# A change to a kernel

A Trainium2 kernel in raw Bass. Each change is traced through the code before it is run; then its result is given, and at the end why.

## The inputs

The reference program's inputs, by name, type and shape:

~~~text
x: float32 [16, 128, 128]
cond_1024: float32 [16, 128]
fside_BxSx3_0: float32 [16, 128, 3]
L0_cond_norm1_w: float32 [128]
L0_cond_qkv_w: float32 [384, 128]
L0_cond_q_norm_w: float32 [8]
L0_cond_k_norm_w: float32 [8]
L0_cond_proj_w: float32 [128, 128]
L0_cond_proj_b: float32 [128]
L0_cond_norm2_w: float32 [128]
L0_cond_w1: float32 [341, 128]
L0_cond_w3: float32 [341, 128]
L0_cond_w2: float32 [128, 341]
L0_cond_ada_w: float32 [768, 128]
L0_cond_ada_b: float32 [768]
L1_cond_norm_g: float32 [128]
L1_cond_norm_b: float32 [128]
L1_cond_Wq: float32 [128, 128]
L1_cond_bq: float32 [128]
L1_cond_Wk: float32 [128, 128]
L1_cond_bk: float32 [128]
L1_cond_Wv: float32 [128, 128]
L1_cond_bv: float32 [128]
L1_cond_emb_W: float32 [128, 256]
L1_cond_emb_b: float32 [256]
L1_cond_sn_g: float32 [128]
L1_cond_sn_b: float32 [128]
L1_cond_out_W: float32 [128, 128]
L1_cond_out_b: float32 [128]
~~~

## The kernel

This version passes the check below. Parts that the changes do not touch are left out, as marked.

~~~python
import math
import numpy as np
import concourse.bass as bass
from concourse import mybir
from concourse.alu_op_type import AluOpType as ALU
from contextlib import ExitStack
F32 = mybir.dt.float32
BF16 = mybir.dt.bfloat16
I32 = mybir.dt.int32
ACT = mybir.ActivationFunctionType
X_AXIS = mybir.AxisListType.X
B, T, D = 16, 128, 128
H = 16
DH = D // H
ROPE = DH // 6 * 6
# ... lines 16 to 20 left out
U = B // UNIT
EARLY = B // 2
EARLY_U = EARLY // UNIT
NG = 4
GRP = B // NG
SLOT = 64
HPC = 4
NC = H // HPC
PAIRS = H // 2
# ... lines 30 to 36 stand in the diff
TWO_PI_C = 2 * math.pi - TWO_PI_A - TWO_PI_B
PI_BELOW = 3.1415925
A1, S1, G1, GB1, A2, S2, G2, A3, S3, GATE, GO, NMOD = range(12)
R_ADA, R_N1, R_PB, R_N2, R_NG, R_NB, R_BK, R_EB, R_SG, R_SB, R_OB, NROW = 0, 6, 7, 8, 9, 10, 11, 12, 14, 15, 16, 17
FIRST_ROWS = 7
HEAD_B = 4
TBL = 4 * DH
LEAD = 5
POOL_NORMS = HEAD_B - LEAD
def is_seq(b):
    return not isinstance(b, int) or 0 <= b < B
def wait(eng, sem, value):
    if not isinstance(value, int) or value > 0:
        eng.wait_ge(sem, value)
# ... lines 51 to 59 left out
def steps(eng, body, next_body=None):
    pipeline(eng, body, 3, B - LEAD, B - 2, -LEAD)
    for t in (B - 2, B - 1, B):
        if next_body is not None:
            next_body(t - B, (t - B) % 2)
        body(t, t % 2)
def at(t, k):
    return isinstance(t, int) and t == k
def before(t, k):
    return isinstance(t, int) and t < k
def is_unit(u):
    return not isinstance(u, int) or 0 <= u < U
def units(eng, body, lead, start=None):
    pipeline(eng, body, 2, U - lead, U, -lead if start is None else start)
def dit_then_linear_attention(nc, x, cond, pos, norm1_w, qkv_w, q_norm_w, k_norm_w, proj_w, proj_b,
# ... lines 75 to 77 left out
    with ctx:
        def sb(name, shape, dt=F32):
            return ctx.enter_context(nc.sbuf_tensor(name, shape, dt))
        def sem(name):
            return ctx.enter_context(nc.semaphore(name))
# ... lines 83 to 93 left out
        qkw = sb("qkw", [128, 2, DH])
# ... lines 95 to 126 left out
        big = sb("big", [128, B, D])
        ms = sb("ms", [128, B])
        ry = sb("ry", [128, B])
        rt = sb("rt", [128, B])
        rstd_x = sb("rstd_x", [128, B])
        xs = [sb(f"xs{p}", [128, D]) for p in range(2)]
        hT = [sb(f"hT{p}", [128, T]) for p in range(2)]
        qk = [sb(f"qk{p}", [128, 2 * H, DH]) for p in range(2)]
        qk2 = [sb(f"qk2{p}", [128, 2 * H, DH]) for p in range(2)]
# ... lines 136 to 143 stand in the diff
        parts = [sb(f"parts{p}", [128, 2, H, SLOT], BF16) for p in range(2)]
        qT = [sb(f"qT{p}", [128, PAIRS, T], BF16) for p in range(2)]
        kT = [sb(f"kT{p}", [128, PAIRS, 2, T], BF16) for p in range(2)]
        nmax = [sb(f"nmax{p}", [128, H]) for p in range(2)]
        mparts = sb("mparts", [128, 128], BF16)
        mT = [sb(f"mT{p}", [128, T], BF16) for p in range(2)]
        probs = [sb(f"probs{c}", [128, HPC, T]) for c in range(NC)]
        vall = sb("vall", [128, B, D])
        vpad = [sb(f"vpad{p}", [128, H, VW]) for p in range(2)]
        oT4 = sb("oT4", [128, NC * T])
        rsum = sb("rsum", [128, H])
        o = sb("o", [128, H, DH])
# ... lines 156 to 160 left out
        rstd1 = sb("rstd1", [128, B])
# ... lines 162 to 169 left out
        mean2 = sb("mean2", [128, B])
        rstd2 = sb("rstd2", [128, B])
# ... lines 172 to 179 left out
        qs = two("qs", UNIT, H, DH)
        qe = two("qe", UNIT, H, DH)
        qsum = sb("qsum", [128, UNIT, H])
        qrec = two("qrec", UNIT, H)
        qx = two("qx", UNIT, H, DH)
# ... lines 185 to 187 left out
        mean3 = sb("mean3", [128, B])
        rstd3 = sb("rstd3", [128, B])
# ... lines 190 to 200 left out
        ld_proj = sem("ld_proj")
        ld_qkv = sem("ld_qkv")
        ld_pos = sem("ld_pos")
        ld_rest = sem("ld_rest")
        consts = sem("consts")
        padded = sem("padded")
        seeded = sem("seeded")
        stored = sem("stored")
        pt = sem("pt")
# ... lines 210 to 215 stand in the diff
        s_qkv = sem("s_qkv")
        s_sq = sem("s_sq")
# ... lines 218 to 224 stand in the diff
        s_st = sem("s_st")
        s_st0 = sem("s_st0")
        s_st1 = sem("s_st1")
        s_s = sem("s_s")
        s_max = sem("s_max")
        s_mh = sem("s_mh")
        s_mp = sem("s_mp")
        s_mTp = sem("s_mTp")
        s_mT = sem("s_mT")
# ... lines 234 to 255 left out
        b_hT = sem("b_hT")
        b_rstd = sem("b_rstd")
        b_late = sem("b_late")
# ... lines 259 to 261 left out
        b_xsT = sem("b_xsT")
# ... lines 263 to 284 left out
        c_rstd = sem("c_rstd")
        c_late = sem("c_late")
        c_xc = sem("c_xc")
        c_xs = sem("c_xs")
        c_xsT = sem("c_xsT")
        c_y = sem("c_y")
        c_yp = sem("c_yp")
        d_hT = sem("d_hT")
        d_hg = sem("d_hg")
        d_hgT = sem("d_hgT")
        d_hs = sem("d_hs")
        d_op = sem("d_op")
        d_rstd = sem("d_rstd")
        d_late = sem("d_late")
        d_th = sem("d_th")
# ... lines 300 to 326 stand in the diff
            return t_[:, :, :].rearrange("p u t -> p (u t)")
        def column(u, j, col):
# ... lines 329 to 334 stand in the diff
                    if not is_unit(u):
                        return
                    wait(g, used, u - 1)
                    x_ = src[:, pair(u), :]
                    if mean is not None:
                        q.tensor_tensor(xs_[:, :, :], x_, mean[:, pair(u)].unsqueeze(2).to_broadcast([128, UNIT, D]),
                                        ALU.subtract).then_inc(centred, 1)
                        g.wait_ge(centred, u + 1)
                        x_ = xs_[:, :, :]
# ... lines 344 to 361 stand in the diff
                if mean is None:
                    q.tensor_tensor(r_, me, me, ALU.mult)
                    q.tensor_tensor(y_, mo, mo, ALU.mult)
                else:
                    q.tensor_tensor(mean[:, cols], me, mo, ALU.add)
# ... lines 367 to 402 stand in the diff
                    u = t + 1
                    g.wait_ge(c_qmax, u + 1)
                    wait(g, c_qe, u - 1)
                    q.tensor_tensor(qs[p1][:, :, :, :], qvb[p1][:, :, 0:D].rearrange("p u (h d) -> p u h d", d=DH),
                                    qmax[p1][:, :, :].unsqueeze(3).to_broadcast([128, UNIT, H, DH]), ALU.subtract).then_inc(c_qs, 1)
                if is_unit(t):
                    g.wait_ge(c_qrec, t + 1)
                    wait(g, c_qxTp, t - 1)
                    q.tensor_tensor(qx[p][:, :, :, :], qe[p][:, :, :, :],
# ... lines 412 to 426 stand in the diff
        def blocks_scalar(a, start=None):
            q = nc.scalar
            def modulated(u, p, sm, src):
                for j in range(UNIT):
                    last = q.activation(hT2[p][:, j, :], src[:, j * T:(j + 1) * T], ACT.Identity,
                                        bias=column(u, j, S2 if sm is b_hT else S3), scale=column(u, j, A2 if sm is b_hT else A3))
                last.then_inc(sm, 1)
            def b_step(t, p):
                def tanh(c):
# ... lines 436 to 440 left out
                if is_unit(t + 2):
                    a.wait_ge(b_xsT, t + 3)
# ... lines 443 to 448 left out
            if start is None:
                return b_step
            units(a, b_step, 2, start)
            def c_step(t, p):
# ... lines 453 to 477 left out
                if is_unit(t + 3):
                    u = t + 3
                    a.wait_ge(c_xsT, u + 1)
# ... lines 481 to 485 left out
            def d_step(t, p):
# ... lines 487 to 492 left out
                    wait(a, d_hs, t + 1)
                if is_unit(t + 1):
                    a.wait_ge(d_hT, t + 2)
                    q.activation(th[p1][:, :], flat(hT2[p1]), ACT.Tanh, scale=0.5).then_inc(d_th, 1)
                if is_unit(t):
                    for j in range(UNIT):
                        last = q.activation(hg[p][:, j, :], bank[2 + p][:, j * T:(j + 1) * T], ACT.Identity,
                                            bias=column(t, j, GO), scale=column(t, j, GATE))
                    last.then_inc(d_hg, 1)
# ... lines 502 to 514 stand in the diff
            me, mo, de, do = bn[:, late, 1], bn[:, late, 4], bn[:, late, 2], bn[:, late, 5]
            m_, r_, y_ = ms[:, late], rt[:, late], ry[:, late]
            def late_rms():
                v.wait_ge(s_bn, B)
                q.tensor_tensor(r_, me, me, ALU.mult)
                q.tensor_tensor(y_, mo, mo, ALU.mult)
                q.tensor_tensor(m_, de, do, ALU.add).then_inc(b_late, 1)
                v.wait_ge(b_late, 1)
                q.tensor_tensor(r_, r_, y_, ALU.add)
# ... lines 524 to 532 stand in the diff
                v.wait_ge(sm, 1)
                q.tensor_scalar(mean[:, late], mean[:, late], 0.5, None, ALU.mult)
                q.tensor_scalar(m_, m_, 1.0 / D, EPS1, ALU.mult, ALU.add)
# ... lines 536 to 543 stand in the diff
                last.then_inc(sm, 1)
            def b_step(t, p):
                def gate(c):
                    u = t + 1
                    if is_unit(u):
                        v.wait_ge(b_th, FC * u + c + 1)
                        q.scalar_tensor_tensor(yg[c][:, :], th[c][:, :], 1.0, bank[GU_BANK[c]][:, 0:UNIT * T], ALU.add,
                                               ALU.mult).then_inc(b_y, 1)
                def gated(c):
                    u = t + 1
                    if is_unit(u):
                        v.wait_ge(b_y, FC * u + c + 1)
                        wait(v, b_fm, u)
                        q.tensor_tensor(ff[c][:, :], bank[GU_BANK[c]][:, UNIT * T:], yg[c][:, :], ALU.mult).then_inc(b_ff, 1)
                if is_unit(t):
                    v.wait_ge(b_fm, t + 1)
                    wait(v, b_fgT, t)
                    q.tensor_tensor(fg[:, :, :], bank[F_BANK][:, 0:UNIT * T].rearrange("p (u t) -> p u t", t=T),
                                    mods[:, pair(t), G2:G2 + 1].to_broadcast([128, UNIT, T]), ALU.mult).then_inc(b_fg, 1)
                gate(0)
# ... lines 564 to 571 stand in the diff
                    q.tensor_tensor(x2[:, pair(t), :], bank[FT_BANK][:, 0:UNIT * D].rearrange("p (u f) -> p u f", f=D),
                                    x1[:, pair(t), :], ALU.add).then_inc(b_x2, 1)
                    v.wait_ge(b_x2, t + 1)
                gated(2)
                if is_unit(t):
                    moments(t, lambda j: x2[:, bass.ds(t * UNIT + j, 1), :].rearrange("p a f -> p (a f)"), b_bn)
            if start is None:
                return b_step
# ... lines 580 to 592 stand in the diff
                    v.wait_ge(c_ctx, t + 1)
                    v.wait_ge(c_krec, t + 1)
                    wait(v, c_yp, t - 1)
                    for j in range(UNIT):
                        last = q.scalar_tensor_tensor(cx[p][:, j, :], bank[5][:, j * D:(j + 1) * D], krec[p][:, j:j + 1],
                                                      blocks[:, :], ALU.mult, ALU.mult)
                    last.then_inc(c_cx, 1)
                if is_unit(t - 1):
                    y_moments(t - 1)
# ... lines 602 to 611 left out
                if is_unit(t + 2):
                    u = t + 2
                    v.wait_ge(c_qvb, u + 1)
                    q.tensor_reduce(qmax[p][:, :, :], qvb[p][:, :, 0:D].rearrange("p u (h d) -> p u h d", d=DH),
# ... lines 616 to 627 left out
                if is_unit(t + 2):
                    u = t + 2
                    v.wait_ge(c_km, u + 1)
                    wait(v, c_kx, u - 1)
                    q.tensor_scalar(knb[p][:, :], kmax[:, :], bias_k[:, 0:1], bias_k[:, 0:1], ALU.subtract, ALU.add).then_inc(c_nb, 1)
            units(v, c_step, 3)
            v.wait_ge(c_y, U)
            y_moments(U - 1)
            v.wait_ge(c_bn, U)
# ... lines 637 to 643 stand in the diff
                    wait(v, d_op, u - 1)
                    q.scalar_tensor_tensor(hs[p1][:, :], th[p1][:, :], 1.0, flat(hT2[p1]), ALU.add, ALU.mult).then_inc(d_hs, 1)
                if is_unit(t):
                    v.wait_ge(d_hgT, t + 1)
                    q.tensor_tensor(res[:, pair(t), :], bank[4 + p][:, 0:UNIT * D].rearrange("p (u f) -> p u f", f=D),
                                    x2[:, pair(t), :], ALU.add).then_inc(s_res, 1)
            units(v, d_step, 2)
        def blocks_tensor(e, start=None):
# ... lines 652 to 656 left out
            def b_step(t, p):
                def hidden(c):
                    u = t + 1
                    if is_unit(u):
                        if c == 0:
                            e.wait_ge(b_hT, u + 1)
                            if at(u, 0):
# ... lines 664 to 669 left out
                def back(c):
                    if is_unit(t):
                        e.wait_ge(b_ff, FC * t + c + 1)
                        if c == 0:
                            wait(e, b_fg, t)
                            if at(t, 0):
# ... lines 676 to 681 left out
                if is_unit(t + 2):
                    e.wait_ge(b_xs, t + 3)
                    wait(e, b_hT, t + 2)
                    turned(bank[X_BANK], lambda j: xs2[p][:, j, :], b_xsT)
# ... lines 686 to 693 left out
            if start is None:
                return b_step
            units(e, b_step, 2, start)
            def c_step(t, p):
# ... lines 698 to 713 left out
                if is_unit(t + 3):
# ... lines 715 to 717 left out
                    turned(bank[0], lambda j: xs2[p1][:, j, :], c_xsT)
# ... lines 719 to 738 left out
            e.wait_ge(b_x2, U)
# ... lines 740 to 755 left out
            e.wait_ge(c_y, U)
            units(e, d_step, 3)
        @block.sync
        def _(sp):
# ... lines 760 to 784 left out
        def _(g):
            q = nc.gpsimd
            q.memset(ident[:, :], 0.0).then_inc(consts, 1)
            g.wait_ge(consts, 1)
            q.affine_select(out=ident[:, :], in_=ident[:, :], compare_op=ALU.not_equal, fill=1.0, base=0,
                            pattern=[[-1, 128]], channel_multiplier=1).then_inc(consts, 1)
            q.memset(w1_n[:, FC - 1, :], 0.0).then_inc(padded, 1)
            q.memset(w3_n[:, FC - 1, :], 0.0).then_inc(padded, 1)
            q.memset(w2_n[:, FFN:], 0.0).then_inc(padded, 1)
            q.memset(identb[:, :], 0.0)
# ... lines 795 to 801 stand in the diff
            bl = blocks[:, :].rearrange("p (a b) -> p a b", b=DH)
            q.affine_select(out=bl, in_=bl, compare_op=ALU.is_ge, fill=0.0, base=0,
                            pattern=[[-DH, H], [0, DH]], channel_multiplier=1).then_inc(consts, 1)
            g.wait_ge(consts, 4)
            q.affine_select(out=bl, in_=bl, compare_op=ALU.is_ge, fill=0.0, base=DH - 1,
                            pattern=[[DH, H], [0, DH]], channel_multiplier=-1).then_inc(consts, 1)
            g.wait_ge(ld_pos, 48)
            for s in range(2):
                own, other = s * DH, 2 * DH + s * DH
                q.tensor_copy(rope[:, :, own + ROPE:own + DH],
                              qkw[:, s:s + 1, ROPE:DH].to_broadcast([128, B, DH - ROPE])).then_inc(pv_g, 1)
                q.memset(rope[:, :, other + ROPE:other + DH], 0.0).then_inc(pv_g, 1)
            g.wait_ge(pv_a, A_SIN)
            q.tensor_scalar(nsin[:, :, :], sincos[:, 0, :, :], -1.0, 1.0, ALU.mult, ALU.mult).then_inc(pv_g, 1)
            g.wait_ge(pv_g, 5)
            for s in range(2):
                for e in range(2):
                    own, other = s * DH, 2 * DH + s * DH
                    w_e = qkw[:, s:s + 1, e:ROPE:2].to_broadcast([128, B, AXES])
                    w_o = qkw[:, s:s + 1, 1 - e:ROPE:2].to_broadcast([128, B, AXES])
# ... lines 822 to 827 stand in the diff
                    if at(t, POOL_NORMS):
                        g.wait_ge(s_xs, b)
                    wait(g, s_xsT, b - 1)
                    q.tensor_tensor(xs[1 - p][:, :], xin[:, bass.ds(b, 1), :].rearrange("p a f -> p (a f)"),
                                    rstd_x[:, bass.ds(b, 1)].to_broadcast([128, D]), ALU.mult).then_inc(s_xs, 1)
            for k in range(2):
                g.wait_ge(consts, 5 + k)
                q.affine_select(out=sel[:, :, :], in_=sel[:, :, :], compare_op=ALU.not_equal, fill=1.0,
# ... lines 836 to 842 stand in the diff
                    return
                wait(g, s_parts, PARTS * (b - 2) + PARTS)
                g.wait_ge(s_qk, b + 1)
                f4 = rope[:, bass.ds(b, 1), :].rearrange("p a (u s d) -> p (a u) s d", u=2, s=2)
                qk4 = qk[p][:, :, :].rearrange("p (s h) d -> p s h d", s=2)
                rot4 = rot[p][:, :, :].rearrange("p (s h) d -> p s h d", s=2)
                pa4 = partner[:, :, :].rearrange("p (s h) d -> p s h d", s=2)
                q.tensor_tensor(rot4, qk4, f4[:, 0, :, :].unsqueeze(2).to_broadcast([128, 2, H, DH]), ALU.mult)
                for e in range(2):
                    last = q.tensor_tensor(pa4[:, :, :, e::2], qk4[:, :, :, 1 - e:ROPE:2],
                                           f4[:, 1, :, e:ROPE:2].unsqueeze(2).to_broadcast([128, 2, H, AXES]), ALU.mult)
                last.then_inc(s_rot, 1)
# ... lines 855 to 870 stand in the diff
            g.wait_ge(pv_g, 13)
            steps(g, step)
            blocks_gpsimd(g)
        @block.scalar
        def _(a):
            q = nc.scalar
            a.dma_start(ada_n[:, :, :], ada_w.rearrange("(c p) f -> p c f", p=128)).then_inc(ld_ada, 16)
            rows = slice(0, HEAD_B)
            a.dma_start(xin[:, rows, :], x[rows, :, :].rearrange("b t f -> t b f")).then_inc(ld_head, 16)
# ... lines 880 to 882 left out
            rows = slice(HEAD_B, B)
            a.dma_start(xin[:, rows, :], x[rows, :, :].rearrange("b t f -> t b f")).then_inc(ld_x, 16)
            a.dma_start(proj_n[:, :], proj_w).then_inc(ld_proj, 16)
            a.wait_ge(ld_head, 16)
            q.activation(big[:, 0:HEAD_B, :], xin[:, 0:HEAD_B, :], ACT.Square).then_inc(pv_a, 1)
            a.wait_ge(pv_v, V_ANG)
# ... lines 889 to 893 left out
            q.activation(big[:, HEAD_B:, :], xin[:, HEAD_B:, :], ACT.Square).then_inc(pv_a, 1)
            def prepare_weights():
                a.wait_ge(pv_v, V_COND)
# ... lines 897 to 906 left out
            a.wait_ge(pv_v, V_MOD)
            def step(t, p):
                q1, q0 = (p + 1) % 2, p
# ... lines 910 to 915 left out
                def stacked(k):
# ... lines 917 to 920 left out
                    js = slice(PAIRS // 2, PAIRS)
# ... lines 922 to 929 left out
                def high(s):
# ... lines 931 to 933 left out
                    if s == 0:
                        a.wait_ge(s_rot, ROT * b + ROT)
                        wait(a, s_st, 2 * (b - 2) + 2)
                    slots = parts[q1][:, s, :, :].rearrange("p h (k d) -> p h k d", d=DH)[:, :, 2 * s:2 * s + 3, :]
                    last = q.activation(slots, rot[q1][:, s * H:(s + 1) * H, :].unsqueeze(2).to_broadcast([128, H, 3, DH]), ACT.Copy)
                    if s == 1:
                        last.then_inc(s_hi, 1)
                if is_seq(t):
                    a.wait_ge(s_mTp, t + 1)
                    wait(a, s_e, NC * (t - 2) + NC)
                    q.activation(mT[q0][:, :], bank[E_BANK[0]][:, 0:T // 2].bitcast(BF16), ACT.Copy).then_inc(s_mT, 1)
# ... lines 945 to 948 left out
                if is_seq(t + 4):
                    b = t + 4
                    q.activation(hT[q0][:, :], bank[W_BANK][:, 0:T], ACT.Identity,
# ... lines 952 to 962 left out
                if is_seq(t + 4):
                    b = t + 4
                    a.wait_ge(s_qkv, b + 1)
                    wait(a, s_ss, SEED * (b - 2) + 1)
                    q.activation(qk2[q0][:, :, :].rearrange("p h d -> p (h d)"), bank[W_BANK][:, 0:2 * D], ACT.Square).then_inc(s_sq, 1)
                if is_seq(t + 4):
                    b = t + 4
                    wait(a, s_rot, ROT * (b - 2) + 1)
                    q.activation(qk[q0][:, :, :].rearrange("p h d -> p (h d)"), bank[W_BANK][:, 0:2 * D], ACT.Copy).then_inc(s_qk, 1)
# ... lines 972 to 992 left out
            def step_with_preparation(t, p):
                step(t, p)
                if at(t, -4):
                    prepare_weights()
                if at(t, 0):
                    a.wait_ge(pv_v, V_MODS)
# ... lines 999 to 1001 left out
        def _(v):
            q = nc.vector
            n = 0
            def count(ins):
                nonlocal n
                n += 1
                ins.then_inc(pv_v, 1)
            def did(ins):
                count(ins)
                v.wait_ge(pv_v, n)
# ... lines 1012 to 1017 left out
            for p in range(2):
                q.memset(vpad[p][:, :, DH:DH + 1], 1.0).then_inc(seeded, 1)
# ... lines 1020 to 1022 left out
            assert n == V_COND
# ... lines 1024 to 1026 left out
            assert n == V_ADA
            v.wait_ge(ld_pos, 48)
            r0, r1 = ang[:, 0, :], ang[:, 1, :]
            did(q.tensor_scalar(turns[:, :], posn[:, :], 1.0 / (2 * math.pi), ROUND, ALU.mult, ALU.add))
            did(q.tensor_scalar(turns[:, :], turns[:, :], -ROUND, None, ALU.add))
            did(q.scalar_tensor_tensor(r0, turns[:, :], -TWO_PI_A, posn[:, :], ALU.mult, ALU.add))
            did(q.scalar_tensor_tensor(r0, turns[:, :], -TWO_PI_B, r0, ALU.mult, ALU.add))
            did(q.scalar_tensor_tensor(r0, turns[:, :], -TWO_PI_C, r0, ALU.mult, ALU.add))
            did(q.scalar_tensor_tensor(r1, r0, -1.0, r0, ALU.mult, ALU.max))
            did(q.tensor_scalar(r1, r1, -1.0, math.pi / 2, ALU.mult, ALU.add))
            did(q.tensor_scalar(r0, r0, PI_BELOW, -PI_BELOW, ALU.min, ALU.max))
            assert n == V_ANG
            v.wait_ge(pt, P_MOD)
            did(q.tensor_tensor(modr[:, 0:2, :], bank[4][:, 0:2 * B].rearrange("p (c b) -> p c b", b=B),
                                par[:, R_ADA:R_ADA + 2].unsqueeze(2).to_broadcast([128, 2, B]), ALU.add))
# ... lines 1042 to 1059 stand in the diff
                did(q.tensor_tensor(modr[:, 2:6, :], bank[0][:, 2 * B:6 * B].rearrange("p (c b) -> p c b", b=B),
                                    par[:, R_ADA + 2:R_ADA + 6].unsqueeze(2).to_broadcast([128, 4, B]), ALU.add))
                count(q.tensor_copy(mods[:, :, G1], modr[:, 2, :]))
                count(q.tensor_scalar(mods[:, :, GB1], modr[:, 2, :], par[:, R_PB:R_PB + 1], None, ALU.mult))
                count(q.tensor_scalar(mods[:, :, A2], modr[:, 4, :], 1.0, par[:, R_N2:R_N2 + 1], ALU.add, ALU.mult))
                count(q.tensor_copy(mods[:, :, S2], modr[:, 3, :]))
                count(q.tensor_copy(mods[:, :, G2], modr[:, 5, :]))
                count(q.tensor_copy(mods[:, :, GATE], condT[:, :]))
                count(q.tensor_scalar(mods[:, :, GO], condT[:, :], par[:, R_OB:R_OB + 1], None, ALU.mult))
                assert n == V_MODS
            def style():
                v.wait_ge(pv_a, A_TANH)
                did(q.scalar_tensor_tensor(csilu[:, :], ctanh[:, :], 1.0, condT[:, :], ALU.add, ALU.mult))
                did(q.tensor_scalar(csilu[:, :], csilu[:, :], 0.5, None, ALU.mult))
# ... lines 1074 to 1076 left out
                assert n == V_LIN
            def biases():
# ... lines 1079 to 1081 left out
                did(q.tensor_tensor(embr[:, :, :], bank[3][:, 3 * D:3 * D + 2 * B].rearrange("p (c b) -> p c b", b=B),
                                    par[:, R_EB:R_EB + 2].unsqueeze(2).to_broadcast([128, 2, B]), ALU.add))
                count(q.tensor_scalar(mods[:, :, A3], embr[:, 0, :], 1.0, par[:, R_SG:R_SG + 1], ALU.add, ALU.mult))
                did(q.tensor_scalar(mods[:, :, S3], embr[:, 0, :], 1.0, par[:, R_SB:R_SB + 1], ALU.add, ALU.mult))
                did(q.tensor_tensor(mods[:, :, S3], mods[:, :, S3], embr[:, 1, :], ALU.add))
                assert n == V_DONE
            def step(t, p):
                q0, q1 = p, (p + 1) % 2
# ... lines 1090 to 1098 left out
                def cut(k):
# ... lines 1100 to 1102 left out
                    both = parts[q0][:, :, :, :].rearrange("p s h (k d) -> p (s h) k d", d=DH)
                    pq = parts[q0][:, 0, :, :].rearrange("p h (k d) -> p h k d", d=DH)
                    pk = parts[q0][:, 1, :, :].rearrange("p h (k d) -> p h k d", d=DH)
                    if k == 0:
                        v.wait_ge(s_hi, b + 1)
                        q.tensor_tensor(rest[:, :, :], rot[q0][:, :, :], both[:, :, 2, :], ALU.subtract).then_inc(s_parts, 1)
                    if k == 1:
                        v.wait_ge(s_parts, PARTS * b + 1)
                        q.tensor_copy(both[:, :, 5, :], rest[:, :, :]).then_inc(s_parts, 1)
                    if k == 2:
                        v.wait_ge(s_parts, PARTS * b + 2)
                        q.tensor_tensor(pq[:, :, 4, :], rest[:, 0:H, :], pq[:, :, 5, :], ALU.subtract).then_inc(s_parts, 1)
                        q.tensor_tensor(pk[:, :, 1, :], rest[:, H:, :], pk[:, :, 5, :], ALU.subtract).then_inc(s_parts, 1)
                        q.tensor_copy(pq[:, :, 3, :], pq[:, :, 5, :]).then_inc(s_parts, 1)
                        q.tensor_copy(pk[:, :, 0, :], pk[:, :, 5, :]).then_inc(s_parts, 1)
                def seed(k):
                    b = t + 4
                    if not is_seq(b):
# ... lines 1121 to 1139 stand in the diff
                    v.wait_ge(s_vall, b + 1)
                    wait(v, s_o, NC * (b - 2) + NC)
                    q.tensor_scalar(vpad[q0][:, :, 0:DH], vall[:, bass.ds(b, 1), :].rearrange("p a (h d) -> p (a h) d", d=DH),
                                    1.0, None, ALU.mult).then_inc(s_vpad, 1)
                if is_seq(t - 1):
                    b = t - 1
                    v.wait_ge(s_oq, b + 1)
                    oq = bank[O_BANK][:, :].rearrange("p (h w) -> p h w", w=VW)
                    q.reciprocal(rsum[:, :], oq[:, :, DH:DH + 1].rearrange("p h a -> p (h a)")).then_inc(s_rec, 1)
                cut(1)
                if is_seq(t - 1):
                    b = t - 1
                    v.wait_ge(s_rec, b + 1)
                    wait(v, s_oTp, b)
                    q.tensor_tensor(o[:, :, :], bank[O_BANK][:, :].rearrange("p (h w) -> p h w", w=VW)[:, :, 0:DH],
                                    rsum[:, :].unsqueeze(2).to_broadcast([128, H, DH]), ALU.mult).then_inc(s_on, 1)
# ... lines 1156 to 1161 stand in the diff
                cut(2)
                rowmax(1)
                rowmax(2)
                if is_seq(t + 2):
                    b = t + 2
                    v.wait_ge(s_st, 2 * b + 1)
                    wait(v, s_e, NC * (b - 2) + NC // 2)
                    sb_ = bank[STACK_BANK][:, :].bitcast(BF16).rearrange("p (s j t) -> p s j t", s=2, t=T)
                    js = slice(0, PAIRS // 2)
                    q.tensor_copy(qT[q0][:, js, :], sb_[:, 0, :, :])
                    q.tensor_copy(kT[q0][0:64, js, 0, :], sb_[0:64, 1, :, :])
                    q.tensor_copy(kT[q0][64:128, js, 1, :], sb_[64:128, 1, :, :]).then_inc(s_st0, 1)
                rowmax(3)
                seed(0)
# ... lines 1176 to 1178 left out
                    wait(v, s_mTp, b)
                    q.tensor_copy(mparts[:, 0:H], nmax[q1][:, :]).then_inc(s_mh, 1)
                seed(1)
                if is_seq(t + 1):
                    b = t + 1
                    v.wait_ge(s_mh, b + 1)
                    q.tensor_tensor(mparts[:, H:2 * H], nmax[q1][:, :], mparts[:, 0:H], ALU.subtract).then_inc(s_mp, 1)
                if is_seq(t - 1):
                    b = t - 1
# ... lines 1188 to 1205 stand in the diff
            steps(v, step_with_preparation, blocks_vector(v))
            blocks_vector(v, 1)
        @block.tensor
        def _(e):
            q = nc.tensor
            e.wait_ge(consts, 2)
            e.wait_ge(ld_first, N_FIRST)
            q.transpose(bank[0][:, 0:FIRST_ROWS], params_a[:, :], ident[0:FIRST_ROWS, 0:FIRST_ROWS])
            q.transpose(bank[0][:, 32:32 + B], cond_n[:, :], ident[0:B, 0:B]).then_inc(pt, 1)
# ... lines 1215 to 1222 left out
            e.wait_ge(pv_v, V_ADA)
# ... lines 1224 to 1228 left out
            def prepare_weights():
# ... lines 1230 to 1242 left out
                e.wait_ge(consts, 4)
                e.wait_ge(pv_v, V_MOD)
            def prepare_biases():
                e.wait_ge(pv_v, V_LIN)
# ... lines 1247 to 1253 left out
            def step(t, p):
                q0, q1 = p, (p + 1) % 2
                def weighted(c):
# ... lines 1257 to 1261 left out
                    for i in range(HPC):
                        h = c * HPC + i
                        dst = bank[E_BANK[c % 2]][:, i * T:(i + 1) * T]
                        q.matmul(dst, kT[q0][:, h // 2, h % 2, :], qT[q0][:, h // 2, :], start=True, stop=False)
                        last = q.matmul(dst, sel[:, h, :], mT[q0][:, :], start=False, stop=True)
# ... lines 1267 to 1281 left out
                def values(c):
# ... lines 1283 to 1288 left out
                    for i in range(HPC):
                        last = q.matmul(bank[O_BANK][VW * i:VW * (i + 1), c * T:(c + 1) * T], vpad[q0][:, c * HPC + i, :],
                                        probs[c][:, i, :], start=True, stop=True)
                    last.then_inc(s_o, 1)
                def stack(half):
# ... lines 1294 to 1296 left out
                    if half == 0:
                        e.wait_ge(s_parts, PARTS * b + PARTS)
# ... lines 1299 to 1301 left out
                    src = parts[q0 if half == 0 else q1]
                    for s in range(2):
                        for j in range(PAIRS // 2):
                            h = half * (H // 2) + 2 * j
                            at = (s * PAIRS // 2 + j) * T // 2
                            last = q.transpose(bank[STACK_BANK][:, at:at + T // 2].bitcast(BF16),
# ... lines 1308 to 1315 left out
                if is_seq(t + 4):
# ... lines 1317 to 1319 left out
                    q.transpose(bank[W_BANK][:, 0:T], xs[q0][:, :], ident[:, :]).then_inc(s_xsT, 1)
# ... lines 1321 to 1334 left out
                if is_seq(t + 4):
                    b = t + 4
                    e.wait_ge(s_hT, b + 1)
                    q.matmul(bank[W_BANK][:, 0:3 * D], hT[q0][:, :], qkvT[:, :], start=True, stop=True).then_inc(s_qkv, 1)
# ... lines 1339 to 1355 left out
            def step_with_preparation(t, p):
                step(t, p)
                if at(t, -4):
                    prepare_weights()
                if at(t, -2):
                    prepare_biases()
                if at(t, -2):
                    e.wait_ge(pv_v, V_MODS)
                if at(t, -1):
                    e.wait_ge(pv_v, V_DONE)
                    e.wait_ge(pv_a, A_DONE)
                    e.wait_ge(consts, 7)
# ... lines 1368 to 1389 left out
~~~

## The check

Each version is built for the chip and then run in the instruction-level simulator with its race detector on. The run must end, and the outputs must be finite and agree with the reference within bounds. A version can fail by a data race, a semaphore race, a deadlock, NaN or inf, wrong values, a read of memory that it has not written, or a refusal by the build. The simulator fills memory that was never written with NaN and refuses most reads of bytes that still belong to an earlier tile. The race detector takes semaphore waits and drains, with what follows from them, as order. Queue order serves between TensorE's matmuls and transposes, except in the row-tile case below; on another engine it does not order a compute instruction's write after an earlier compute instruction's read, whatever the distance. It also counts as data races, when nothing orders them, two engines on one PSUM bank and 32-partition quadrant, reads included; two matmuls from different row tiles of one tiling mode into one bank and quadrant; and two Pool instructions in which different Q7 cores both read or both write the same 16 partitions, the cores being counted from each operand's start partition. A wait on an engine's compute instruction covers its earlier compute instructions. Most reads of SBUF or PSUM bytes last written under another tensor's name are refused, padding included.

## Change 1, to the kernel above

~~~diff
--- before.py
+++ after.py
@@ -30,7 +30,6 @@
 VW = 32
 EPS0, EPS1 = 1e-6, 1e-5
 SCALE = DH ** -0.5
-MAGIC = 0x5F3759DF
 ROUND = 1.5 * 2.0 ** 23
 TWO_PI_A = 6.28125
 TWO_PI_B = float(np.float32(round((2 * math.pi - TWO_PI_A) * 2 ** 21) / 2 ** 21))
@@ -136,8 +135,7 @@
         qv_ms = [sb(f"qv_ms{p}", [128, 2 * H]) for p in range(2)]
         qv_s = [sb(f"qv_s{p}", [128, 2 * H]) for p in range(2)]
         qv_y = [sb(f"qv_y{p}", [128, 2 * H]) for p in range(2)]
-        qv_t = sb("qv_t", [128, 2 * H])
-        three_halves = sb("three_halves", [128, 2 * H])
+        minus_half = sb("minus_half", [128, 2 * H])
         partner = sb("partner", [128, 2 * H, ROPE])
         rot = [sb(f"rot{p}", [128, 2 * H, DH]) for p in range(2)]
         rest = sb("rest", [128, 2 * H, DH])
@@ -210,6 +208,7 @@
         pv_v = sem("pv_v")
         pv_a = sem("pv_a")
         pv_g = sem("pv_g")
+        s_rx = sem("s_rx")
         s_xs = sem("s_xs")
         s_xsT = sem("s_xsT")
         s_hT = sem("s_hT")
@@ -218,7 +217,7 @@
         s_qk = sem("s_qk")
         s_vall = sem("s_vall")
         s_ss = sem("s_ss")
-        s_newton = sem("s_newton")
+        s_root = sem("s_root")
         s_rot = sem("s_rot")
         s_hi = sem("s_hi")
         s_parts = sem("s_parts")
@@ -300,27 +299,13 @@
         d_xc = sem("d_xc")
         d_xs = sem("d_xs")
         d_xsT = sem("d_xsT")
-        NEWT, ROT, PARTS, SEED = 12, 3, 6, 4
-        RSTEPS, LSTEPS = 14, 14
+        ROOT, ROT, PARTS, SEED = 1, 3, 6, 2
+        RSTEPS, LSTEPS = 4, 4
         N_FIRST, N_SMALL, N_REST = 16 * 3, 16 * 9, 16 * 12
         P_COND, P_ADA, P_QKV, P_MOD, P_MODS, P_PAR, P_W1, P_W3, P_W2, P_BIAS = range(1, 11)
         A_SQUARE, A_SIN, A_QKV, A_SQUARES, A_TANH, A_DONE = 1, 2, 3, 4, 5, 10
-        V_COND, V_ADA, V_ANG, V_MOD, V_RSTD, V_RSTDS, V_MODS, V_LIN, V_DONE = 2, 4, 12, 15, 28, 41, 50, 54, 60
+        V_COND, V_ADA, V_ANG, V_MOD, V_MS, V_MSS, V_MODS, V_LIN, V_DONE = 2, 4, 12, 15, 17, 19, 28, 32, 38
         block = ctx.enter_context(nc.Block())
-        def rsqrt(v, sm, base, y_, s_, t_):
-            n = base
-            def did(ins):
-                nonlocal n
-                n += 1
-                ins.then_inc(sm, 1)
-                v.wait_ge(sm, n)
-            did(nc.vector.tensor_scalar(t_.bitcast(I32), s_.bitcast(I32), 1, None, ALU.logical_shift_right))
-            did(nc.vector.tensor_scalar(y_.bitcast(I32), t_.bitcast(I32), -1.0, float(MAGIC), ALU.mult, ALU.add))
-            for _ in range(3):
-                did(nc.vector.tensor_tensor(t_, y_, y_, ALU.mult))
-                did(nc.vector.scalar_tensor_tensor(t_, t_, -0.5, s_, ALU.mult, ALU.mult))
-                did(nc.vector.scalar_tensor_tensor(y_, t_, 1.5, y_, ALU.add, ALU.mult))
-            return n
         def pair(u):
             return bass.ds(u * UNIT, UNIT)
         def flat(t_):
@@ -329,6 +314,7 @@
             return mods[:, bass.ds(u * UNIT + j, 1), col:col + 1].rearrange("p a f -> p (a f)")
         def blocks_gpsimd(g):
             q = nc.gpsimd
+            early, late = slice(0, EARLY), slice(EARLY, B)
             def normed(src, mean, rstd, centred, made, used):
                 def step(t, p):
                     u, xs_ = t, xs2[p]
@@ -344,18 +330,10 @@
                     q.tensor_tensor(xs_[:, :, :], x_, rstd[:, pair(u)].unsqueeze(2).to_broadcast([128, UNIT, D]),
                                     ALU.mult).then_inc(made, 1)
                 return step
-            def newton(sm, rstd, k):
-                y_, s_, t_ = rstd[:, 0:EARLY], ms[:, 0:EARLY], rt[:, 0:EARLY]
-                n = 6 + 4 * k
+            def root(sm, rstd, cols, n):
                 g.wait_ge(sm, n)
-                q.tensor_tensor(t_, y_, y_, ALU.mult).then_inc(sm, 1)
-                g.wait_ge(sm, n + 1)
-                q.tensor_tensor(t_, t_, s_, ALU.mult).then_inc(sm, 1)
-                g.wait_ge(sm, n + 2)
-                q.tensor_tensor(t_, three_halves[:, 0:EARLY], t_, ALU.subtract).then_inc(sm, 1)
-                g.wait_ge(sm, n + 3)
-                q.tensor_tensor(y_, y_, t_, ALU.mult).then_inc(sm, 1)
-            def half_square(sm, mean, eps):
+                q.tensor_tensor(rstd[:, cols], ms[:, cols], minus_half[:, cols], ALU.pow).then_inc(sm, 1)
+            def mean_square(sm, mean, eps):
                 cols = slice(0, EARLY)
                 me, mo, de, do = bn[:, cols, 1], bn[:, cols, 4], bn[:, cols, 2], bn[:, cols, 5]
                 m_, r_, y_ = ms[:, cols], rt[:, cols], ry[:, cols]
@@ -367,36 +345,36 @@
                     q.tensor_tensor(r_, me, mo, ALU.subtract)
                 q.tensor_tensor(m_, de, do, ALU.add).then_inc(sm, 1)
                 g.wait_ge(sm, 1)
-                q.tensor_scalar(m_, m_, 0.5 / D, 0.5 * eps, ALU.mult, ALU.add)
+                q.tensor_scalar(m_, m_, 1.0 / D, eps, ALU.mult, ALU.add)
                 if mean is None:
                     q.tensor_tensor(r_, r_, y_, ALU.add).then_inc(sm, 1)
                 else:
                     q.tensor_scalar(mean[:, cols], mean[:, cols], 0.5, 0.0, ALU.mult, ALU.add)
                     q.tensor_tensor(r_, r_, r_, ALU.mult).then_inc(sm, 1)
                 g.wait_ge(sm, 2)
-                q.tensor_scalar(r_, r_, 0.25 if mean is None else 0.125, 0.0, ALU.mult, ALU.add).then_inc(sm, 1)
+                q.tensor_scalar(r_, r_, 0.5 if mean is None else 0.25, 0.0, ALU.mult, ALU.add).then_inc(sm, 1)
                 g.wait_ge(sm, 3)
                 q.tensor_tensor(m_, m_, r_, ALU.add).then_inc(sm, 1)
             g.wait_ge(s_bn, EARLY)
-            half_square(b_rstd, None, EPS0)
-            for k in range(3):
-                newton(b_rstd, rstd1, k)
-            g.wait_ge(b_rstd, 18)
+            mean_square(b_rstd, None, EPS0)
+            root(b_rstd, rstd1, early, 4)
+            g.wait_ge(b_rstd, 5)
             b_normed = normed(x1, None, rstd1, None, b_xs, b_xsT)
             def b_step(t, p):
                 if at(t, EARLY_U):
+                    root(b_late, rstd1, late, RSTEPS - 1)
                     g.wait_ge(b_late, RSTEPS)
                 b_normed(t, p)
             pipeline(g, b_step, 2, EARLY_U, U, 0)
             g.wait_ge(b_bn, EARLY_U)
-            half_square(c_rstd, mean2, EPS1)
-            for k in range(3):
-                newton(c_rstd, rstd2, k)
-            g.wait_ge(c_rstd, 18)
+            mean_square(c_rstd, mean2, EPS1)
+            root(c_rstd, rstd2, early, 4)
+            g.wait_ge(c_rstd, 5)
             c_normed = normed(x2, mean2, rstd2, c_xc, c_xs, c_xsT)
             def c_step(t, p):
                 p1 = 1 - p
                 if at(t + 3, EARLY_U):
+                    root(c_late, rstd2, late, LSTEPS - 1)
                     g.wait_ge(c_late, LSTEPS)
                 c_normed(t + 3, p1)
                 if is_unit(t + 1):
@@ -412,15 +390,14 @@
                                     qrec[p][:, :, :].unsqueeze(3).to_broadcast([128, UNIT, H, DH]), ALU.mult).then_inc(c_qx, 1)
                 if at(t, EARLY_U):
                     g.wait_ge(c_bn, EARLY_U)
-                    half_square(d_rstd, mean3, EPS1)
-                for k in range(3):
-                    if at(t, EARLY_U + 1 + k):
-                        newton(d_rstd, rstd3, k)
+                    mean_square(d_rstd, mean3, EPS1)
+                    root(d_rstd, rstd3, early, 4)
             units(g, c_step, 3)
-            g.wait_ge(d_rstd, 18)
+            g.wait_ge(d_rstd, 5)
             d_normed = normed(y, mean3, rstd3, d_xc, d_xs, d_xsT)
             def d_step(t, p):
                 if at(t, EARLY_U):
+                    root(d_late, rstd3, late, LSTEPS - 1)
                     g.wait_ge(d_late, LSTEPS)
                 d_normed(t, p)
             pipeline(g, d_step, 2, EARLY_U, U, 0)
@@ -502,13 +479,6 @@
                 if is_unit(t + 2):
                     modulated(t + 2, p, d_hT, bank[0 + p])
             units(a, d_step, 2)
-        def early_seed(v, sm, rstd):
-            v.wait_ge(sm, 4)
-            nc.vector.tensor_scalar(rt[:, 0:EARLY].bitcast(I32), ms[:, 0:EARLY].bitcast(I32), 1, None,
-                                    ALU.logical_shift_right).then_inc(sm, 1)
-            v.wait_ge(sm, 5)
-            nc.vector.tensor_scalar(rstd[:, 0:EARLY].bitcast(I32), rt[:, 0:EARLY].bitcast(I32), -1.0,
-                                    float(MAGIC - 2 ** 22), ALU.mult, ALU.add).then_inc(sm, 1)
         def blocks_vector(v, start=None):
             q = nc.vector
             late = slice(EARLY, B)
@@ -524,9 +494,7 @@
                 q.tensor_scalar(m_, m_, 1.0 / D, EPS0, ALU.mult, ALU.add).then_inc(b_late, 1)
                 v.wait_ge(b_late, 2)
                 q.scalar_tensor_tensor(m_, r_, 0.5, m_, ALU.mult, ALU.add).then_inc(b_late, 1)
-                v.wait_ge(b_late, 3)
-                assert rsqrt(v, b_late, 3, rstd1[:, late], m_, r_) == RSTEPS
-            def late_std(mean, rstd, sm):
+            def late_std(mean, sm):
                 q.tensor_tensor(mean[:, late], me, mo, ALU.add)
                 q.tensor_tensor(r_, me, mo, ALU.subtract)
                 q.tensor_tensor(m_, de, do, ALU.add).then_inc(sm, 1)
@@ -536,8 +504,6 @@
                 q.scalar_tensor_tensor(r_, r_, 0.25, r_, ALU.mult, ALU.mult).then_inc(sm, 1)
                 v.wait_ge(sm, 2)
                 q.tensor_tensor(m_, m_, r_, ALU.add).then_inc(sm, 1)
-                v.wait_ge(sm, 3)
-                assert rsqrt(v, sm, 3, rstd[:, late], m_, r_) == LSTEPS
             def moments(u, src, sm):
                 for j in range(UNIT):
                     last = q.bn_stats(bn[:, bass.ds(u * UNIT + j, 1), :].rearrange("p a s -> p (a s)"), src(j))
@@ -564,8 +530,6 @@
                 gated(0)
                 gate(1)
                 gated(1)
-                if at(t, EARLY_U + 2):
-                    early_seed(v, c_rstd, rstd2)
                 gate(2)
                 if is_unit(t):
                     v.wait_ge(b_fgT, t + 1)
@@ -580,13 +544,11 @@
             late_rms()
             units(v, b_step, 2, start)
             v.wait_ge(b_bn, U)
-            late_std(mean2, rstd2, c_late)
+            late_std(mean2, c_late)
             def y_moments(u):
                 moments(u, lambda j: y[:, bass.ds(u * UNIT + j, 1), :].rearrange("p a f -> p (a f)"), c_bn)
             def c_step(t, p):
                 p1 = 1 - p
-                if at(t, EARLY_U + 1):
-                    early_seed(v, d_rstd, rstd3)
                 if is_unit(t - 1):
                     v.wait_ge(c_y, t)
                 if is_unit(t):
@@ -637,7 +599,7 @@
             def d_step(t, p):
                 p1 = 1 - p
                 if at(t, 0):
-                    late_std(mean3, rstd3, d_late)
+                    late_std(mean3, d_late)
                 if is_unit(t + 1):
                     u = t + 1
                     v.wait_ge(d_th, u + 1)
@@ -795,7 +757,7 @@
             q.memset(sel[:, :, :], 0.0)
             q.memset(blocks[:, :], 1.0)
             q.memset(ones[:, :], 1.0)
-            q.memset(three_halves[:, :], 1.5).then_inc(consts, 1)
+            q.memset(minus_half[:, :], -0.5).then_inc(consts, 1)
             g.wait_ge(consts, 3)
             q.affine_select(out=identb[:, :], in_=identb[:, :], compare_op=ALU.not_equal, fill=1.0, base=0,
                             pattern=[[-1, 128]], channel_multiplier=1)
@@ -822,6 +784,10 @@
                     q.tensor_tensor(rope[:, :, own + e:own + ROPE:2], sincos[:, 1, :, :], w_e, ALU.mult).then_inc(pv_g, 1)
                     sn = sincos[:, 0, :, :] if e else nsin[:, :, :]
                     q.tensor_tensor(rope[:, :, other + e:other + ROPE:2], sn, w_o, ALU.mult).then_inc(pv_g, 1)
+            def input_root(rows, ready):
+                g.wait_ge(pv_v, ready)
+                q.tensor_tensor(rstd_x[:, rows], ms[:, rows], minus_half[:, rows], ALU.pow).then_inc(s_rx, 1)
+            input_root(slice(0, HEAD_B), V_MS)
             def input_normed(t, p):
                 b = t + 5
                 if is_seq(b) and not before(t, POOL_NORMS):
@@ -836,7 +802,8 @@
                                 base=-H * k, pattern=[[-1, H], [0, 128]], channel_multiplier=1).then_inc(consts, 1)
             def step(t, p):
                 if at(t, POOL_NORMS):
-                    g.wait_ge(pv_v, V_RSTDS)
+                    input_root(slice(HEAD_B, B), V_MSS)
+                    g.wait_ge(s_rx, 2)
                 input_normed(t, p)
                 b = t + 4
                 if not is_seq(b):
@@ -855,16 +822,8 @@
                 g.wait_ge(s_rot, ROT * b + 1)
                 q.tensor_tensor(rot[p][:, :, 0:ROPE], rot[p][:, :, 0:ROPE], partner[:, :, :], ALU.add).then_inc(s_rot, 1)
                 g.wait_ge(s_ss, SEED * b + SEED)
-                y_, s_, t_ = qv_y[p][:, :], qv_s[p][:, :], qv_t[:, :]
-                for k in range(3):
-                    q.tensor_tensor(t_, y_, y_, ALU.mult).then_inc(s_newton, 1)
-                    g.wait_ge(s_newton, NEWT * b + 4 * k + 1)
-                    q.tensor_tensor(t_, t_, s_, ALU.mult).then_inc(s_newton, 1)
-                    g.wait_ge(s_newton, NEWT * b + 4 * k + 2)
-                    q.tensor_tensor(t_, three_halves[:, :], t_, ALU.subtract).then_inc(s_newton, 1)
-                    g.wait_ge(s_newton, NEWT * b + 4 * k + 3)
-                    q.tensor_tensor(y_, y_, t_, ALU.mult).then_inc(s_newton, 1)
-                    g.wait_ge(s_newton, NEWT * b + 4 * k + 4)
+                q.tensor_tensor(qv_y[p][:, :], qv_s[p][:, :], minus_half[:, :], ALU.pow).then_inc(s_root, 1)
+                g.wait_ge(s_root, ROOT * b + ROOT)
                 g.wait_ge(s_rot, ROT * b + 2)
                 q.tensor_tensor(rot[p][:, :, :], rot[p][:, :, :],
                                 qv_y[p][:, :].unsqueeze(2).to_broadcast([128, 2 * H, DH]), ALU.mult).then_inc(s_rot, 1)
@@ -1042,18 +1001,17 @@
             count(q.tensor_scalar(mods[:, :, A1], modr[:, 1, :], 1.0, par[:, R_N1:R_N1 + 1], ALU.add, ALU.mult))
             count(q.tensor_copy(mods[:, :, S1], modr[:, 0, :]))
             assert n == V_MOD
-            def input_rstd(rows):
+            def input_ms(rows):
                 nonlocal n
                 did(q.tensor_reduce(ms[:, rows], big[:, rows, :], X_AXIS, ALU.add))
                 did(q.tensor_scalar(ms[:, rows], ms[:, rows], 1.0 / D, EPS0, ALU.mult, ALU.add))
-                n = rsqrt(v, pv_v, n, rstd_x[:, rows], ms[:, rows], rt[:, rows])
             v.wait_ge(pv_a, A_SQUARE)
-            input_rstd(slice(0, HEAD_B))
-            assert n == V_RSTD
-            def other_rstd():
+            input_ms(slice(0, HEAD_B))
+            assert n == V_MS
+            def other_ms():
                 v.wait_ge(pv_a, A_SQUARES)
-                input_rstd(slice(HEAD_B, B))
-                assert n == V_RSTDS
+                input_ms(slice(HEAD_B, B))
+                assert n == V_MSS
             def other_modulations():
                 v.wait_ge(pt, P_PAR)
                 count(q.tensor_copy(par[:, FIRST_ROWS:], bank[3][:, 0:NROW - FIRST_ROWS]))
@@ -1121,19 +1079,11 @@
                         return
                     if k == 0:
                         v.wait_ge(s_sq, b + 1)
-                        wait(v, s_newton, NEWT * (b - 2) + NEWT)
                         q.tensor_reduce(qv_ms[q0][:, :], qk2[q0][:, :, :], X_AXIS, ALU.add).then_inc(s_ss, 1)
-                    else:
-                        v.wait_ge(s_ss, SEED * b + k)
                     if k == 1:
-                        q.tensor_scalar(qv_s[q0][:, :], qv_ms[q0][:, :], 0.5 / DH, 0.5 * EPS0, ALU.mult, ALU.add).then_inc(s_ss, 1)
-                    if k == 2:
-                        q.tensor_scalar(qv_ms[q0][:, :].bitcast(I32), qv_s[q0][:, :].bitcast(I32), 1, None,
-                                        ALU.logical_shift_right).then_inc(s_ss, 1)
-                    if k == 3:
-                        wait(v, s_rot, ROT * (b - 2) + ROT)
-                        q.tensor_scalar(qv_y[q0][:, :].bitcast(I32), qv_ms[q0][:, :].bitcast(I32), -1.0,
-                                        float(MAGIC - 2 ** 22), ALU.mult, ALU.add).then_inc(s_ss, 1)
+                        v.wait_ge(s_ss, SEED * b + 1)
+                        wait(v, s_root, ROOT * (b - 2) + ROOT)
+                        q.tensor_scalar(qv_s[q0][:, :], qv_ms[q0][:, :], 1.0 / DH, EPS0, ALU.mult, ALU.add).then_inc(s_ss, 1)
                 cut(0)
                 if is_seq(t):
                     b = t
@@ -1156,6 +1106,8 @@
                 if is_seq(t + 5) and before(t, POOL_NORMS):
                     b = t + 5
                     wait(v, s_xsT, b - 1)
+                    if at(t, -LEAD):
+                        v.wait_ge(s_rx, 1)
                     q.tensor_scalar(xs[q1][:, :], xin[:, bass.ds(b, 1), :].rearrange("p a f -> p (a f)"),
                                     rstd_x[:, bass.ds(b, 1)], None, ALU.mult).then_inc(s_xs, 1)
                 rowmax(0)
@@ -1188,18 +1140,14 @@
                     v.wait_ge(s_prT, b + 1)
                     q.tensor_tensor(x1[:, bass.ds(b, 1), :].rearrange("p a f -> p (a f)"), bank[P_BANK][:, 0:D],
                                     xin[:, bass.ds(b, 1), :].rearrange("p a f -> p (a f)"), ALU.add).then_inc(s_x1, 1)
-                seed(2)
                 if is_seq(t - 1):
                     v.wait_ge(s_x1, t)
-                seed(3)
                 if is_seq(t - 1):
                     q.bn_stats(bn[:, bass.ds(t - 1, 1), :].rearrange("p a s -> p (a s)"),
                                x1[:, bass.ds(t - 1, 1), :].rearrange("p a f -> p (a f)")).then_inc(s_bn, 1)
-                if at(t, B - LEAD + 1):
-                    early_seed(v, b_rstd, rstd1)
             def step_with_preparation(t, p):
                 step(t, p)
-                for k, prepare in ((-4, other_rstd), (-4, other_modulations),
+                for k, prepare in ((-4, other_ms), (-4, other_modulations),
                                    (-4, style), (-2, biases)):
                     if at(t, k):
                         prepare()
~~~

### Trace

1. Hunks in order.
 - `MAGIC` goes. `qv_t` and `three_halves` go, and `minus_half` [128, 32] comes in. `s_rx` is new, and `s_newton` becomes `s_root`.
 - Constants: `ROOT` 1, `SEED` 4 to 2, `RSTEPS`/`LSTEPS` 14 to 4, and the `V_*` marks are renumbered. `rsqrt` is removed.
 - Pool blocks: `newton` becomes `root`, one `ALU.pow` on `ms`. `half_square` becomes `mean_square`. `b_late`, `c_late` and `d_late` get a Pool root.
 - Vector blocks: `early_seed` and the tails of `late_rms` and `late_std` go.
 - Pool preamble: memset of `minus_half`, then `input_root` on `s_rx`.
 - Pool step: one pow into `qv_y`. Vector step: `seed` shrinks to two parts, and a wait on `s_rx` is added.

2. Preparation counts. `V_MOD` is 15. `input_ms` makes two `did` calls, giving 17 = `V_MS`. `other_ms` adds two, giving 19 = `V_MSS`. The old marks grew 41, 50, 54, 60, which are gaps of 9, 4 and 6, so the new ones are 28, 32, 38. They match. `input_ms` keeps `nonlocal n` without assigning it, which is harmless because `did` does the counting.

3. Is `minus_half` written before its first read? Its memset takes the place of the old one with `.then_inc(consts, 1)`, so `consts` still reaches 3, and Pool runs `g.wait_ge(consts, 3)` before `input_root`. The Trainium skill warns that consecutive Pool instructions are not a barrier between cores. Here that wait exists, and every operand starts at partition 0, so each core stays on its own 16 partitions.

4. Input root, first trip. Pool waits `pv_v` 17, reads `ms[:, 0:4]`, writes `rstd_x[:, 0:4]` and sets `s_rx` to 1. Vector at t = -5 takes b = 0 and runs `v.wait_ge(s_rx, 1)` before reading `rstd_x[:, 0]`. Steps -4 to -2 read columns 1 to 3, behind the same wait. Could this be a cycle? Pool's earlier printed waits are on `consts`, `ld_pos`, `pv_a` `A_SIN` and `pv_g`. Vector reaches 17 without `s_rx`, so no cycle appears.

5. Input root, second trip. At t = -1 Pool waits `pv_v` 19, reads `ms[:, 4:16]`, writes `rstd_x[:, 4:16]`, then runs `g.wait_ge(s_rx, 2)` before `input_normed` with b = 4. Vector reaches 19 at the end of its step -4, and before that it needs only Pool steps that precede t = -1. Columns 4 to 15 are disjoint from those vector reads. Both `s_rx` increments come from Pool in order, so a wait for 1 has only one meaning.

6. Who overwrites `ms` after these reads? Pool's `mean_square` on columns 0:8 comes after its own `s_rx` 2 wait. Vector's `late_rms` on 8:16 follows `v.wait_ge(s_bn, B)`. That depends on `x1` of late sequences, hence on `xs` that Pool made after `s_rx` 2. Ordered.

7. Query and key norms. For b, `seed(0)` raises `s_ss` to 2b+1 and `seed(1)` to 2b+2. Pool waits `SEED * b + SEED` = 2b+2, then raises `s_root` to b+1. For b = 0: `s_ss` 1, 2 and `s_root` 1. For b = 2, `seed(1)` waits `s_root` >= 1, which is the root of b = 0, before overwriting `qv_s[0]`. For b = 15 it waits 14, the root of b = 13. Scalar's `wait(a, s_ss, SEED * (b - 2) + 1)` still names `seed(0)` of b-2, the only printed reader of `qk2`.

8. The removed waits in `seed`. The old `s_newton` wait stood before the write of `qv_ms`. Does anything now order `seed(0)` of b against the read in `seed(1)` of b-2 on the same engine? The step between runs `v.wait_ge(s_ss, SEED * b + 1)` for b-1. That increment belongs to a later Vector instruction, so it covers `seed(1)` of b-2.

9. The old `s_rot` wait protected `qv_y` when Vector wrote it. Now Pool writes `qv_y[p]`, and its last reader is the final `rot` multiply of b-2, also on Pool. Before the pow, Pool runs `g.wait_ge(s_rot, ROT * b + 1)`, met by a Pool instruction after that multiply. The read is finished. The pow's result is fenced by `g.wait_ge(s_root, ROOT * b + ROOT)`.

10. Vector neighbours of removed `seed(2)` and `seed(3)`. `rest` is read in `cut(2)` and rewritten by the next `cut(0)`. `seed(1)` waits after `seed(0)`, which comes behind `cut(2)`, and in the tail the `s_x1` wait does the same. `bn_stats` still has `v.wait_ge(s_x1, t)` in front. `mparts` keeps `s_mh` and `s_mTp`.

11. Early statistics. `mean_square` raises its semaphore to 1, 2, 3, 4. `root(..., 4)` waits 4, which the last `m_` add sets, and raises it to 5. Pool waits 5 before normalising in blocks b, c and d. Values: `m_` is (de+do)/D + eps. The other term is 0.5(me²+mo²) for RMS and 0.25(me-mo)² for variance. Dropping the halving of all terms matches the removed Newton form, which used half the mean square.

12. Late statistics. `late_rms` and `late_std` raise to 3 on Vector. Pool waits `RSTEPS - 1` = 3, raises to 4 and waits 4. Vector waits only for 1 and 2, which Pool's increment cannot meet early. `mean[:, late]` is written before increment 2, so it is visible to Pool.

13. Does Vector's next `late_std` overwrite `ms[:, late]` while Pool's pow still reads it? For c, Vector first waits `b_bn` U. Late units there depend on `b_xs`, made after `b_late` 4. For d, Vector waits `c_y` U, which depends on `c_xs` after `c_late` 4. Vector's own last read of `rt` and `ms` is covered by its later waits such as `b_x2`.

14. Removed `early_seed` carried waits on `b_rstd`, `c_rstd` and `d_rstd`. Could `bn` be overwritten under Pool's `mean_square`? Rewrites of `bn` columns 0:8 come from `x2` or `y` moments, and each such unit descends from `xs` Pool made after its root. No printed moments write follows the `y` statistics.

15. `at(t, EARLY_U)` in Pool's `c_step` already guarded the removed `half_square`. `root` now sits in the same branch, while the three later guarded steps vanish. The body of `pipeline` is left out. `d_rstd` 5 is awaited after `units`, so the branch must run, as the old 18 required.

16. Legality. The pow takes three fp32 SBUF operands of equal shape: 4, 8, 12 or 32 columns. The Trainium skill does not say whether Pool's `TENSOR_TENSOR` takes pow; it bars PSUM, and none is touched. Bases are positive by eps, so no NaN arises.

17. Weighing: no printed fault. The riskiest new access is Pool's pow reading `qv_s[p]` across engines. It is closed by `g.wait_ge(s_ss, SEED * b + SEED)` one way and `wait(v, s_root, ROOT * (b - 2) + ROOT)` the other. The forecast is a pass, with acceptance and accuracy of pow on Pool the remaining doubt.

Verdict before the run: it passes the check (chance of passing: 84 in 100).

### Result

The version failed with a data race.

~~~text
RaceCondition: Single-core race (core 0)
WRITE(xs20) without proper synchronization with prior op READ(xs20) which is PE instruction #1411, but this WRITE is only synchronized with PE instructions through #1407.
Prior Instruction I-4172 :  PE Matmult wait:S[b_hT]>=R[PE_tmp_4162] out=[dt.float32@bank7_set:[[512, 128], [1, 128]]] in=[dt.float32@ident_set:[[128, 128], [1, 128]], dt.float32@xs20_set:[[256, 128], [1, 128]]] start_tensor_calc=True stop_tensor_calc=True is_transpose=True tile_size=(128, 128) tile_position=(0, 0) 
Current Instruction I-441 :  PL TensorTensor wait:S[c_rstd]>=5 out=[dt.float32@xs20_set:[[256, 128], [1, 256]]] in=[dt.float32@x2_set:[[2048, 128], [1, 256]], dt.float32@mean2_set:[[16, 128], [1, 2], [0, 128]]] op=AluOpType.subtract  update:S[c_xc]++1
~~~

## Trying a fix

The message sets Pool's `c_xc` subtract, behind `c_rstd` 5, against a block-b transpose, PE #1411, that still reads `xs20`; Pool is ordered only through #1407. The first uses of both `xs2` buffers in block c wait on `c_xsT` with counts -1 and 0, so `wait` emits nothing. The old `c_rstd` 18 needed Vector's `early_seed` at `EARLY_U + 2`, after `b_th` waits likely behind the last block-b transposes. The change removed it, leaving `b_bn` `EARLY_U`, which stops short of units `U - 2` and `U - 1`. Pool must wait for `b_xsT` to reach `U` before `c_normed`; one wait there covers both buffers. Entry to block d needs none: Pool's `c_qmax` wait for the last unit likely follows its `c_xsT` transpose through Vector's `c_qvb`.

~~~diff
--- before.py
+++ after.py
@@ -371,4 +371,5 @@
             root(c_rstd, rstd2, early, 4)
             g.wait_ge(c_rstd, 5)
+            g.wait_ge(b_xsT, U)
             c_normed = normed(x2, mean2, rstd2, c_xc, c_xs, c_xsT)
             def c_step(t, p):
~~~

Scalar's wait `b_xsT` t + 3 for unit t + 2 shows one increment per unit, so `U` marks the last block-b transpose and orders both buffers. Pool has by then issued every `b_xs`, and nothing in block b needs Pool's block c, so no cycle should arise. The remaining risk is another order that `early_seed` supplied, in blocks c or d, which this race stopped the run from reaching; the rewrites of `bn`, `ms` and `rt` recount as ordered. Chance of passing: 88 in 100.

The patched version passed the check.

The run confirms that `b_xsT` at `U` closes the race and that no second fault stood behind it in the check; it was not run on a chip. The patch cures the fault and keeps the change whole. It orders a little more than the fault asks: buffer 0 needs only `U - 1`, so that count before unit 0 and `U` before unit 1 would also serve. The relays through `b_th` and `c_qvb` rest partly on left-out lines.

## Why change 1 failed

The rule comes from the code: the first write of a buffer in a new phase must be ordered after the old phase's last read of it, by that phase's reader semaphore or by a chain of waits or drains behind that read, because a `u - 1` wait on the new one asks for nothing on the first trip of each buffer. Block b's own last wait, at u = 7, asks for 6, which leaves the reads of its last two units open.

Before the change, Vector's seed at t = 6 came after a `b_th` wait for unit 7, and so likely after PE's last transposes. A chip would be exposed too: the Trainium skill's architecture page says that engines run in parallel, synchronize only through semaphores, and that unsynced access is a real hazard. Corruption on a chip: not run.

The trace in hindsight. Step 14 stopped short, though what it says of `bn` holds. It listed the "Removed `early_seed` carried waits on `b_rstd`, `c_rstd` and `d_rstd`" but tested only `bn`. Step 11 noted that "Pool waits 5 before normalising" without drawing the consequence: the fifth increment is now Pool's own, whereas the old `c_rstd` 5 and 6 came from Vector deep in block b.

No step took `normed` across the phase change, where `used` turns from `b_xsT` into `c_xsT` while `xs2[p]` stays the same. That, the guard `value > 0` in `wait`, `at(t, EARLY_U + 2)` and the `b_th` wait of `gate` are all printed. Running u = 0 and 1 of block c by hand would have shown both buffers written with no fresh wait on PE.

Step 17 consequently named the wrong access as riskiest, and its "no printed fault" was false. The doubt in step 16 about `ALU.pow` on Pool was not the failure; the patched version keeps it and passes.

To carry over. When a change moves work between engines and drops a semaphore handshake, list everything the other engine had already waited for at that point. Then run the first trips of the next phase on every shared buffer, where a `u - 1` style wait emits nothing.
